# A change to a kernel

A Trainium2 kernel in Tile. Each change is traced through the code before it is run; then its result is given, and at the end why.

## The inputs

From the reference program:

~~~python
kernel_name = 'mk_gnn_resnorm_d1_gnn_r8_2b60a8'
~~~

The reference program's inputs, by name, type and shape:

~~~text
x: float32 [1250, 512]
src: int32 [40000]
dst: int32 [40000]
edge_attr_3: float32 [40000, 3]
edge_weight: float32 [40000]
L0_gnn_W1: float32 [128, 128]
L0_gnn_b1: float32 [128]
L0_gnn_W2: float32 [20, 384]
L0_gnn_b2: float32 [384]
L0_gnn_W3: float32 [128, 384]
L0_gnn_b3: float32 [384]
L0_gnn_U: float32 [128, 128]
L0_gnn_V: float32 [128, 128]
L0_gnn_Wu1: float32 [256, 128]
L0_gnn_bu1: float32 [128]
L0_gnn_Wu2: float32 [128, 384]
L0_gnn_bu2: float32 [384]
~~~

## The kernel

This version passes the check below. Parts that the changes do not touch are left out, as marked.

~~~python
import itertools
import math
from contextlib import ExitStack
import numpy as np
import concourse.bass as bass
import concourse.tile as tile
from concourse import mybir
from concourse._compat import with_exitstack
F32 = mybir.dt.float32
F16 = mybir.dt.float16
BF16 = mybir.dt.bfloat16
F32R = mybir.dt.float32r
# ... lines 13 to 16 left out
PSUM = bass.MemoryType.PSUM
P = 128
# ... lines 19 to 21 left out
N_RBF = 20
# ... lines 23 to 26 left out
FEAT = 32
BIAS_ROWS = 65
CARRY = 4
CHUNK = 512
# ... lines 31 to 33 left out
MARGIN = 8
# ... lines 35 to 71 left out
):
    nc = tc.nc
    n_nodes, width = x.shape
    n_edges = src.shape[0]
    NB = -(-n_nodes // P)
# ... lines 77 to 79 left out
    NCP = NGR * CPG
# ... lines 81 to 84 left out
    sh.n_nodes, sh.width, sh.n_edges, sh.NB, sh.tail = n_nodes, width, n_edges, NB, tail
    sh.NCH, sh.NGR, sh.NCP = NCH, NGR, NCP
    const = ctx.enter_context(tc.tile_pool(name="const", bufs=1))
# ... lines 88 to 94 left out
    front = front_scope.enter_context(tc.tile_pool(name="front", bufs=1))
    ps_front = front_scope.enter_context(tc.tile_pool(name="ps_front", bufs=1, space=PSUM))
    front_scope.enter_context(tc.manual_schedule())
    full = n_edges // CHUNK
    rest = n_edges - full * CHUNK
# ... lines 100 to 125 left out
        for _ in range(n):
# ... lines 127 to 226 left out
        turn_tiles(ps.tile([P, TPC, P], F32, name="tp", bufs=bufs), t, col, per, to)
# ... lines 228 to 238 left out
    def turn_s(blocks):
        tp = ps_front.tile([P, 4 * P], F32, name="xs", bufs=2)
# ... lines 241 to 246 left out
    def inner_layer(s_t, blocks):
        step = blocks[1] - blocks[0]
# ... lines 249 to 254 left out
    sh.bias = const.tile([BIAS_ROWS, V + 2 * C], BF16, name="bias")
# ... lines 256 to 259 left out
        for row in range(32, BIAS_ROWS, 32):
# ... lines 261 to 267 left out
        for room, blocks in enumerate(((1, 2, 3, 4), (5, 6, 7, 8), (0, 9)))
# ... lines 269 to 289 left out
    ends = front.tile([NCP, 2], F32)
# ... lines 291 to 342 left out
def load_nodes(engine, sh, to, first, end, cols, at=0):
# ... lines 344 to 369 left out
    nc.scalar.activation(wave, turn, AF.Sin, scale=TWO_PI)
# ... lines 371 to 383 left out
def second_table(tc, sh):
    nc = tc.nc
    NB, width, x1, ident = sh.NB, sh.width, sh.x1, sh.ident
    with tc.tile_pool(name="upd1", bufs=1) as one, tc.tile_pool(
        name="upd2", bufs=1
    ) as two, tc.tile_pool(name="ps_upd", bufs=1, space=PSUM) as ps_upd:
# ... lines 390 to 395 left out
        for b in range(NB):
            tp = ps_upd.tile([P, 4, P], F32, name="tp", bufs=2)
# ... lines 398 to 413 left out
            vv_p = ps_upd.tile([P, 3, C], F32)
# ... lines 415 to 424 left out
        for b in range(NB):
            np_ = ps_upd.tile([P, P], F32, name="tp", bufs=2)
# ... lines 427 to 441 left out
            row = two.tile([P, width], F32)
# ... lines 443 to 455 left out
def normalize(tc, sh, pool, row, y, low, high, node):
    nc = tc.nc
    stats = pool.tile([P, 6], F32, name="stats")
    nc.vector.bn_stats(stats, row)
    moments = pool.tile([P, 2], F32, name="moments")
    nc.vector.bn_aggr(moments, stats)
    scale = pool.tile([P, 1], F32, name="scale")
# ... lines 463 to 470 left out
def first_table(tc, sh):
    nc = tc.nc
    NB = sh.NB
    with tc.tile_pool(name="node1", bufs=1) as one, tc.tile_pool(
        name="node2", bufs=2
    ) as two, tc.tile_pool(name="ps_node", bufs=2, space=PSUM) as ps_node:
        s_t = one.tile([C, NB * P], F32)
        h_t = one.tile([C, NB * P], F32)
        for b0 in range(0, NB, 4):
            n = min(4, NB - b0)
            cols = slice(b0 * P, (b0 + n) * P)
            tp = ps_node.tile([P, 4 * P], F32)
# ... lines 483 to 492 left out
            table_row(nc, sh, pp, b, two.tile([P, V + 2 * C], F32, name="row"))
# ... lines 494 to 501 left out
def windowed(tc, sh):
    nc = tc.nc
    NB, NGR, NCH, width = sh.NB, sh.NGR, sh.NCH, sh.width
# ... lines 505 to 507 left out
    BANK = 512
    EPG = TPC * CPG
    CASTS = 2
# ... lines 511 to 521 left out
    NT = len(batches)
# ... lines 523 to 540 left out
    with tc.tile_pool(
        name="msg", bufs=4
    ) as pool, tc.manual_schedule(), ExitStack() as banks:
# ... lines 544 to 553 left out
        eps = pool.tile([P, 1], F32, name="eps", bufs=1)
# ... lines 555 to 600 left out
        def work():
            return ps_work.tile([P, BANK], F32, name="work")
# ... lines 603 to 626 left out
        def make_turns(g, n, part):
# ... lines 628 to 635 left out
            elif part in (1, 2):
                for k in range(part - 1, min(part, n)):
                    cols = slice(k * N_RBF * EPG, (k + 1) * N_RBF * EPG)
# ... lines 639 to 665 left out
        def turn_basis(g):
            tp = work()
# ... lines 668 to 705 left out
        def distances(t):
            g, i = batches[t]
            onehots[t] = pool.tile([P, CPG, P], F16, name="one", bufs=3)
            for j in tiles(g, i):
                e = g * EPG + i * CPG + j
                nc.scalar.activation(
                    onehots[t][:, j, :], number[:, :P], AF.Abs, bias=low[:, e : e + 1]
                )
        def mark_sources(t):
            g, i = batches[t]
            for j in tiles(g, i):
                e = g * EPG + i * CPG + j
                one = onehots[t][:, j, :]
                nc.scalar.activation(
                    one, one, AF.Relu, scale=less[:, e : e + 1], bias=worth[:, e : e + 1]
# ... lines 721 to 723 left out
        def new_banks(name, sizes):
# ... lines 725 to 727 left out
            return [
                of.tile([P, n, BANK], F32, name=f"{name}_{k}") for k, n in enumerate(sizes)
# ... lines 730 to 732 left out
        def edge_factors(t):
            g, i = batches[t]
            for j in tiles(g, i):
                rows = slice(j * FEAT, j * FEAT + N_RBF + 1)
                made = nc.tensor.matmul(
                    made_in[t][:, j, :V], turned[g][rows, i, :], sh.w2_sb[rows, :],
# ... lines 739 to 741 left out
        def messages(t):
            g, i = batches[t]
            msg = rows_of.pop(t)
# ... lines 745 to 775 left out
        def add_messages(t):
            g, i = batches[t]
            if i == 0:
                aggs[g] = ps_sum.tile([P, width], F32, name="agg")
            agg, msg, js = aggs[g], msgs.pop(t), tiles(g, i)
            for j in js:
                nc.tensor.matmul(
                    agg[j * WIN : (j + 1) * WIN, :], hots[t][:, j, :],
                    msg[:, j, :width], start=(i == 0), stop=False, skip_group_check=True,
                )
            for c in range(3):
                for j in js:
                    nc.tensor.matmul(
                        agg[j * WIN : (j + 1) * WIN, c * C : (c + 1) * C],
                        spread[t][:, j, c, :], msg[:, j, width:],
                        start=False, stop=(i == last_tile(g, j) and c == 2),
                        skip_group_check=True,
                    )
        def count_links(t):
# ... lines 795 to 797 left out
            adj, one, pair, js = adjs[g], onehots.pop(t), pairs.pop(t), tiles(g, i)
            to = adj[:, : PARTS * REACH].rearrange("s (p n) -> s p n", n=REACH)
            if i == 0 and g:
                nc.tensor.matmul(
                    to[:, :, : REACH - GSPAN], ident, passed.pop(g),
                    start=True, stop=False, skip_group_check=True,
                )
            for j in js:
                m = lanes(g, i, j)
                at = j * SHARE
                nc.tensor.matmul(
# ... lines 809 to 811 left out
                    skip_group_check=True,
                )
        def close_group(g):
            agg, rows = aggs.pop(g), group_rows(g)
            if g % 2 == 0:
                assert rows == P
                sums[g] = pool.tile([P, width], F32, name="sums_0", bufs=1)
                nc.scalar.copy(sums[g], agg)
            else:
                own = min(rows, KEPT)
                nc.scalar.copy(sums[g][:own, :], agg[:own, :])
            if g < NGR - 1:
                close_links(g)
            if g % 2 and g + 2 < NGR:
                assert rows == P
                sums[g + 2] = pool.tile([P, width], F32, name="sums_1", bufs=2)
                nc.scalar.copy(sums[g + 2][P - WIN :, :], agg[P - WIN :, :])
        def clear_unused(g):
            rows = group_rows(g)
            if rows < KEPT:
                assert rows == P - WIN
                nc.vector.memset(sums[g][rows:KEPT, :], 0.0)
        def close_links(g):
            adj = links(g)
            if g + 1 < NGR:
                passed[g + 1] = pool.tile([P, PARTS, REACH - GSPAN], F32, name="passed", bufs=1)
                nc.scalar.copy(passed[g + 1], adj[:, :, GSPAN:])
            high = pool.tile([P, PARTS, GSPAN], F32, name="high", bufs=1)
            nc.scalar.activation(
                high, adj[:, :, :GSPAN], AF.Identity, scale=1.0 / PACK, bias=sh.shifts[:, 0:1]
            )
            nc.scalar.activation(kept(g, 1), high, AF.Identity, bias=sh.shifts[:, 1:2])
        def kept(g, h):
            return by_group[:, h, :, g * GSPAN : (g + 1) * GSPAN]
        def low_counts(g):
            nc.vector.scalar_tensor_tensor(
                kept(g, 0), kept(g, 1), -PACK, links(g)[:, :, :GSPAN], op0=ALU.mult, op1=ALU.add
            )
            del adjs[g]
        passed = {}
        def reach(g):
            return tiles(g, 0)[-1] * SHARE + WIN
        def links(g):
            return adjs[g][:, : PARTS * REACH].rearrange("s (p n) -> s p n", n=REACH)[:, :, : reach(g)]
        x1s = {}
        blks = {}
# ... lines 858 to 864 stand in the diff
            )
        node_x = sh.node_x
        def fetch_nodes(b):
            rows = sh.n_nodes + MARGIN - b * P
            nc.gpsimd.memset(node_x[rows // 32 * 32 :, :], 0.0)
            load_nodes(nc.sync, sh, node_x[:, None, :], b, b + 1, slice(0, width), b)
        QUARTER = P // 4
        def fetch_part(b, k):
            low, high, node = places(sh, b)
            first, end = max(low, k * QUARTER), min(high, (k + 1) * QUARTER)
            at_node = node + first - low
            for i, j in by_sixteen(end - first):
# ... lines 877 to 883 left out
        def keep_part(b, k):
            rows = slice(k * QUARTER, (k + 1) * QUARTER)
            after_factors(nc.sync.dma_start(
                resid[b * P + rows.start : b * P + rows.stop, :], sh.h_t[rows, :width]
            ))
        def take_block(b):
            blk, xb = blks.pop(b), node_x
# ... lines 891 to 895 left out
            )
            nc.vector.tensor_add(x1[:, V:], xb[:, V:], blk[:, V:])
            x1s[b] = x1
        def keep_rest(b):
            both = sh.h_t[:, :width]
            nc.vector.tensor_add(both, x1s[b], node_x)
            if b == NB - 1:
                rest[b] = both
# ... lines 904 to 910 stand in the diff
                )
            x_t = pool.tile([P, 4, P], F32, name="x_t", bufs=1)
            nc.scalar.copy(x_t.rearrange("p i n -> p (i n)"), tp)
            upd[b] = [x_t]
        def times_u(b):
            x_t = upd[b][0]
            vu_p = work() if b < NB - 1 else ps_sum.tile([P, BANK], F32, name="adj")
            for i in range(3):
                nc.tensor.matmul(
                    vu_p[:, i * C : (i + 1) * C], x_t[:, i, :], sh.u_sb, start=True, stop=True,
                )
            vu = pool.tile([P, V], F32, name="vu", bufs=1)
            nc.scalar.copy(vu, vu_p[:, :V])
# ... lines 924 to 930 stand in the diff
                )
            square = pool.tile([P, V], F32, name="square", bufs=1)
            nc.scalar.activation(square, vv_p[:, :V], AF.Square)
            vv = vv_p[:, :V]
            if b < NB - 1:
                vv = pool.tile([P, V], F32, name="vv", bufs=1)
                nc.scalar.copy(vv, vv_p[:, :V])
            upd[b].extend((vv, square))
        def over_parts(out, flat, first):
            parts = flat.rearrange("p (c k) -> p k c", k=3)
            for k in range(3):
                lhs, rhs = (parts[:, k, :], ident) if first else (ident, parts[:, k, :])
                nc.tensor.matmul(out, lhs, rhs, start=(first and k == 0), stop=(k == 2))
        def add_parts(b):
            flat = upd[b].pop()
            total = pool.tile([P, C], F32, name="s1", bufs=1)
            nc.vector.tensor_reduce(
                total, flat.rearrange("p (c k) -> p c k", k=3), AX.X, ALU.add
            )
            upd[b].append(total)
        def lengths(b):
            square = upd[b].pop()
            tp = work()
            if b in by_vector:
                nc.tensor.transpose(tp[:, :P], square, ident)
            else:
                over_parts(tp[:, :P], square, True)
            upd[b].append(tp)
        def ready_root():
            nc.scalar.activation(rooted, quarter, AF.Sqrt)
        def ready_curve():
            nc.scalar.activation(rooted, quarter, AF.Silu)
        def root(b):
            tp = upd[b].pop()
            n_t = pool.tile([C, P], F32, name="n_t", bufs=1)
            nc.scalar.activation(n_t, tp[:, :P], AF.Sqrt)
            upd[b].append(n_t)
        def hidden(b):
            x_t, vu, vv, n_t = upd[b]
            hp = work()
# ... lines 971 to 973 left out
        def curve(b):
            hp = upd[b][0]
            h_t = pool.tile([C, P], F32, name="h_t", bufs=1)
            nc.scalar.activation(h_t, hp[:, :P], AF.Silu, bias=sh.bu1_sb)
            upd[b] = upd[b][1:] + [h_t]
        def layer(out, h_t, h, stop):
            bias = sh.bias[:, V + h * C : V + (h + 1) * C]
            nc.tensor.matmul(out, sh.ones_r, bias, start=True, stop=False)
            nc.tensor.matmul(out, h_t, sh.wu2_sb[:, h, :], start=False, stop=stop)
        def factors(b):
            vu, vv, h_t = upd[b]
            sp = work()
            if b == NB - 1:
                nc.tensor.matmul(sp[:, : 2 * C], sh.ones_r, sh.bias[:, V:], start=True, stop=False)
# ... lines 988 to 994 left out
            upd[b].append(sp)
            if b < NB - 2:
                keep_scale(b)
        def keep_scale(b):
            sp = upd[b].pop()
            s1 = pool.tile([P, C], F32, name="s1", bufs=1)
            nc.scalar.copy(s1, sp[:, :C])
            upd[b].append(s1)
        def factors_of_s(b):
            upd[b][0] = layer_of_s(upd[b][0])
        def layer_of_s(h_t):
            sp = work()
            layer(sp[:, :C], h_t, 1, True)
            return sp
        def scale_row(b):
            vu, vv, h_t, s1 = upd[b]
            row = x1s[b][:, :V]
            nc.vector.tensor_mul(
                row.rearrange("p (c k) -> p c k", k=3),
# ... lines 1014 to 1016 left out
        def dot_ahead(b):
# ... lines 1018 to 1021 left out
            nc.vector.tensor_reduce(
                dot, prod.rearrange("p (c k) -> p c k", k=3), AX.X, ALU.add
# ... lines 1024 to 1036 left out
        def end_row(b):
            h_t, prod = upd.pop(b)
            s = x1s[b][:, V:]
            if b == NB - 1:
# ... lines 1041 to 1043 left out
                ended.append(
# ... lines 1045 to 1050 left out
            sp = work()
            layer(sp[:, :C], h_t, 1, False)
            over_parts(sp[:, :C], prod, False)
            nc.scalar.copy(x1s[b][:, V:], sp[:, :C])
        def part_row(b, k):
            cols = slice(0, width if b < NB - 1 else V)
            to = upper[:, b, cols]
            if k == 0:
                nc.scalar.copy(to, x1s[b][:, cols])
            else:
                nc.vector.tensor_sub(lower[:, b, cols], x1s[b][:, cols], to.bitcast(F32))
        accs, rest, ended = {}, {}, []
        KEPT_APART = 4
        in_factors = (1, 3, 5, 2)
        out_banks = {}
# ... lines 1066 to 1074 stand in the diff
            return to.rearrange("p h f -> p (h f)").rearrange("p (n f) -> p n f", f=width)
        def rows_from(ap, first, n):
            return ap[first * P : (first + n) * P, :].rearrange("(n p) f -> p n f", p=P)
        def load_begun(first):
# ... lines 1079 to 1086 stand in the diff
        def load_rest():
            to = five_rows()
            nc.sync.dma_start(to[:, :KEPT_APART, :], rows_from(resid, 0, KEPT_APART))
            for b in range(KEPT_APART):
                rest[b] = to[:, b, :]
        def add_begun(bs):
            for b in bs:
                for part in partial.pop(b):
                    behind_rows(nc.gpsimd.tensor_add(rest[b], rest[b], part))
        def behind_rows(made):
            if ended:
                tc.add_manual_dep(
                    made.ins, ended[0].ins.name, sync,
                    reason="so that DVE ends the last rows with no other engine at its ports",
                )
        casts = {}
        def cast_counts(copy, name, bufs, size, blocks):
            to = pool.tile([P, size, P], F32R, name=name, bufs=bufs)
            n = 0
            for begin, end, b, wide in blocks:
                m = (end - begin) * wide
                view = counts[:, begin:end, b * P : (b + wide) * P]
                if wide > 1:
                    assert end == begin + 1
                    view = view.rearrange("s a (b n) -> s (a b) n", n=P)
                cast = copy(to[:, n : n + m, :], view)
                behind_rows(cast)
                for k in range(m):
                    casts[(begin, b + k) if wide > 1 else (begin + k, b)] = to[:, n + k, :]
                n += m
        def products(acc, b, first, end, start, stop):
            for a in range(first, end):
                for k, rows in enumerate((upper, lower)):
                    nc.tensor.matmul(
                        acc, casts[a, b], rows[:, a, :],
                        start=(start and a == first and k == 0),
                        stop=(stop and a == end - 1 and k == 1),
                    )
        begun, partial = {}, {}
        def begin_out(chain, a):
            b, begin, end = chain
            if a == begin:
                accs[b] = ps_sum.tile([P, BANK], F32, name="begun")
            products(accs[b], b, a, a + 1, a == begin, a == end - 1)
            if a == end - 1 and b < NB - 2:
                copy_begun(b, chain)
# ... lines 1133 to 1139 stand in the diff
        def store_begun(chain, to):
            n = row_order.index(chain)
            nc.sync.dma_start(spilled[n * P : (n + 1) * P, :], to)
        def join_rest(chain):
            to = rest.pop(chain[0])
            nc.vector.tensor_add(to, to, sh.h_t[:, :width])
            store_begun(chain, to)
        def join_kept(b):
            nc.gpsimd.tensor_add(rest[b], rest[b], sh.h_t[:, :width])
        def add_out(b, first, end):
            new = b not in accs
# ... lines 1151 to 1188 stand in the diff
                    sh.out[node + i : node + j, cols], row[low + i : low + j, cols]
                )
        last_step = {}
        for t, (g, _) in enumerate(batches):
            last_step[g] = t
        first, early, late, dve, mid, amid = {}, {}, {}, {}, {}, {}
        def at(when, step, rank, fn, *args):
            when.setdefault(step, []).append((rank, fn, args))
        for g in range(NGR):
            end = last_step[g] + 1
            at(early, end, 0, close_group, g)
            if g == NGR - 1:
                at(dve, end - 4, 9, clear_unused, g)
                at(early, end, 0.3, close_links, g)
# ... lines 1203 to 1209 stand in the diff
                at(early, t, 5, mark_sources, t + 1)
        for g in range(1, NGR, 2):
            base, n = 4 * g - 4, min(2, NGR - g)
            if base:
                at(amid, base - 3, 4, make_turns, g, n, 0)
            else:
                at(dve, 0, 4, make_turns, g, n, 0)
            at(dve, max(0, base - 2), 5, make_turns, g, n, 1)
            at(dve, base - 1 if base else 1, 6, make_turns, g, n, 2)
            at(*((early, base + 1, 5.5) if base else (dve, 1, 7)), make_turns, g, n, 3)
            at(amid, base + 2, 5, make_basis, g)
            at(first, base + 3, 1, turn_basis, g)
            if n > 1:
                at(amid, base + 4, 4, make_basis, g + 1)
                at(early, base + 5, 1, turn_basis, g + 1)
        begins, ends = [], {}
        for b in range(NB):
            begin = last_step[2 * b + 1] + 1
            begins.append(begin)
            if b < NB - 1:
                assert begin == 8 * b + 8
                at(late, begin, 1, sum_block, b, 0)
                at(first, begin + 1, 1, sum_block, b, 1)
                links_at = (
                    (dve, 1, 1, take_block), (dve, 2, 6, keep_rest), (early, 3, 6, turn_nodes),
                    (early, 4, 1, times_u), (late, 4, 1, times_uv), (late, 5, 1, lengths),
                    (first, 6, 3, root), (late, 6, 1, hidden), (first, 7, 1, curve),
                    (late, 7, 1, factors), (dve, 8, 1, scale_row), (dve, 9, 3, dot_row),
                )
                last = (early, 10, 6)
                if b == NB - 2:
                    links_at = (
                        (dve, 1, 1, take_block), (dve, 2, 6, keep_rest), (early, 2, 1, turn_nodes),
                        (early, 3, 1, times_u), (late, 3, 1, times_uv), (late, 4, 1, lengths),
                        (early, 5, 6, root), (early, 6, 1, hidden), (early, 6, 6, curve),
                        (first, 8, 5, factors), (first, 8, 6, keep_scale), (first, 8, 7, scale_row),
                        (first, 8, 8, dot_row), (early, 8, -1, factors_of_s),
                    )
                    last = (early, 8, -0.8)
                elif b == NB - 3:
                    last = (late, 10, 1)
            else:
                at(early, begin, 0.1, sum_block, b, 0)
                at(early, begin, 0.35, sum_block, b, 1)
                links_at = (
                    (dve, 0, 3, take_block), (dve, 2, 4, keep_rest), (early, 1, 6, turn_nodes),
                    (early, 2, 1, times_uv), (late, 2, 1, times_u), (late, 3, 1, lengths),
                    (first, 4, 3, root), (early, 4, 1, hidden), (first, 5, 1, curve),
                    (early, 5, 1, factors), (dve, 6, 1, scale_row),
# ... lines 1259 to 1261 left out
            if b in by_vector:
                if b < NB - 1:
                    at(first, begin + 4, 0, add_parts, b)
                    at(early, begin + 8, -0.9, add_parts, b)
                else:
                    at(dve, begin + 2, 3, add_parts, b)
                    at(dve, begin + 2, 3.5, dot_ahead, b)
            if b < NB - 1:
                for k in range(4):
                    at(mid, begin - 5 + k, 1, fetch_part, b, k)
            else:
                at(dve, begin - 3, 9, fetch_nodes, b)
            if b < KEPT_APART:
                for k in range(4):
                    at(mid, begin + 7 + k // 2, 2, keep_part, b, k)
            for when, step, rank, fn in links_at:
                at(when, begin + step, rank, fn, b)
            when, step, rank = last
            if begin + step < NT:
                ends[b] = end = begin + step
                at(when, end, rank, end_row, b)
                parts = (first, end + 1, 2), (dve, end + 1, 6)
            else:
                ends[b] = end = begin + step
                at(when, end, rank, end_row, b)
                parts = ((dve, end - 1, 2),)
            if b == NB - 3:
                parts = parts[0], (dve, NT - 1, 5)
            if b == NB - 2:
                parts = (early, NT, 0.5), (dve, NT, 7)
            for k, (when, step, rank) in enumerate(parts):
# ... lines 1293 to 1299 stand in the diff
        for b, _, end in sorted(chains):
            begun[b] = end
        units = [(chain, a) for chain in chains for a in range(*chain[1:])]
        slots = (
            (0, early), (0, late), (1, late), (2, early), (2, late), (3, early), (3, late),
            (4, early), (4, late), (5, late), (6, late), (7, early), (7, late), (7, late),
        )
        after = 0
        free_slots = [(8 * c + step, when) for c in range(3, NB) for step, when in slots]
        for chain, a in units:
            ready = max(ends[a] + 2, last_step[2 * chain[0] + 1] + 3, after)
            while free_slots[0][0] < ready:
                free_slots.pop(0)
            step, when = free_slots.pop(0)
            if a == chain[1]:
                block = (a, chain[2], chain[0], 1)
                at(dve, step - 1, 9, cast_counts, nc.scalar.copy, "cast", CASTS, NB - 1, [block])
            at(when, step, 8, begin_out, chain, a)
# ... lines 1318 to 1374 stand in the diff
                fn(*args)
        att_r = sh.att_r
        def turn_u():
            tp = work()
            nc.tensor.transpose(tp[:, :C], sh.u_sb, ident)
            ut = pool.tile([C, P], F32, name="n_t", bufs=1)
            nc.scalar.copy(ut, tp[:, :C])
            upd["ut"] = ut
        def make_uv():
            tp = work()
            nc.tensor.matmul(tp[:, :C], upd.pop("ut"), sh.v_sb, start=True, stop=True)
            nc.scalar.copy(uv_sb, tp[:, :C])
        at(late, 1, 1, turn_u)
        at(late, 2, 1, make_uv)
        def turn_attr(k, tp):
            sh.turn_tiles(tp, att_r, k, 3, sh.attr[:, :, :, k])
# ... lines 1391 to 1402 left out
        ps_sum = banks.enter_context(tc.tile_pool(name="ps_sum", bufs=1, space=PSUM))
        [eb] = new_banks("eb", [CPG])
        made_in.update({t: eb for t in range(NT - 3)})
        all_links = ps_sum.tile([P, BANK], F32, name="adj")
        fades_at = spare_columns(all_links)
        turn_basis(0)
        for k in range(3):
            to = (
                ps_sum.tile([P, BANK], F32, name=("agg", "begun")[k]) if k < 2 else work()
# ... lines 1412 to 1414 left out
        for g in range(1 + FADES, NGR, FADES):
            at(early, 4 * g - 3, 6, bring_fades, g)
# ... lines 1417 to 1423 left out
        behind = set(amid) - {last + 1 for last in last_step.values()}
        for t in range(max(*first, *early, *late, *dve, *mid) + 1):
            if t < NT:
                messages(t)
            if t == NT - 4:
                assert all(len(tiles(*batches[u])) == CPG // 2 for u in range(NT - 3, NT))
                made_in[NT - 3], made_in[NT - 2] = new_banks("halves", [CPG // 2] * 2)
                made_in[NT - 1] = made_in[NT - 3]
            if t == NT - 1:
                out_banks.update(zip(in_factors, new_banks("out", [1] * CPG), strict=True))
# ... lines 1434 to 1438 left out
            run(early, t)
# ... lines 1440 to 1444 left out
                gather(t + ahead, made if t + ahead < NT - 2 else None)
            if t in behind:
                count_links(t - 1)
            run(mid, t)
            run(late, t)
            run(dve, t)
        soon_out = 0, 1, 2
        for k, rows in enumerate((upper, lower)):
            for b in soon_out:
# ... lines 1454 to 1471 stand in the diff
def _general(ctx, tc, sh):
    nc = tc.nc
    n_edges, width, NB = sh.n_edges, sh.width, sh.NB
    lane, ident = sh.lane, sh.ident
    nc.vector.memset(sh.xt[:, NB - 1, :], 0.0)
    nc.scalar.dma_start(
        sh.xt[:, : NB - 1, :], sh.x[: (NB - 1) * P, :].rearrange("(b p) f -> p b f", p=P)
# ... lines 1479 to 1481 left out
    EP = max(p for p in range(1, P + 1) if n_edges % p == 0)
    EJ = n_edges // EP
    NG = n_edges // (GROUP * P) + NB
    NT = NG * GROUP
    edges = ctx.enter_context(tc.tile_pool(name="edges", bufs=1))
    sh.bu2_sb = edges.tile([P, 2, C], F32, name="bu2_sb")
    for h, first in ((0, 0), (1, 2 * C)):
# ... lines 1489 to 1498 left out
    sort_pool = sort_scope.enter_context(tc.tile_pool(name="sort", bufs=1))
# ... lines 1500 to 1505 left out
    assert EJ <= sh.NGR * TPC * CPG
    weight_e = sh.weight.rearrange("p g t -> p (g t)")[:EP, :EJ]
    nc.sync.dma_start(weight_e, sh.edge_weight.rearrange("(p j) -> p j", p=EP))
    before = edges.tile([P, P], F32)
    diff = sort_pool.tile([P, P], I32)
    nc.gpsimd.iota(diff, pattern=[[1, P]], base=0, channel_multiplier=-1)
    nc.vector.tensor_scalar(before, diff, 0.0, None, op0=ALU.is_gt)
# ... lines 1513 to 1538 left out
    assert EJ <= width
    mine = sh.nodes[:EP, : NB * EJ].rearrange("p (b j) -> p b j", b=NB)
    upto = sort_pool.tile([EP, NB, EJ], F32)
    for b in range(NB):
        nc.vector.tensor_scalar(mine[:, b, :], blk_i, float(b), None, op0=ALU.is_equal)
        nc.vector.tensor_tensor_scan(
            upto[:, b, :], ones[:EP, :EJ], mine[:, b, :], 0.0, op0=ALU.mult, op1=ALU.add
        )
    total = sort_pool.tile([EP, NB], F32)
    nc.vector.tensor_copy(total, upto[:, :, EJ - 1])
    start = edges.tile([P, NB], F32)
    end = edges.tile([P, NB], F32)
    first = sort_pool.tile([EP, NB], F32)
    with tc.tile_pool(name="ps_sort", bufs=1, space=PSUM) as ps_sort:
        rows_before = ps_sort.tile([EP, NB], F32)
        nc.tensor.matmul(rows_before, before[:EP, :EP], total, start=True, stop=True)
        count = ps_sort.tile([P, NB], F32)
        nc.tensor.matmul(count, ones[:EP, :P], total, start=True, stop=True)
        groups_i = edges.tile([P, NB], I32)
        nc.vector.tensor_scalar(groups_i, count, float(GROUP * P - 1), None, op0=ALU.add)
# ... lines 1559 to 1563 left out
        nc.vector.tensor_tensor_scan(end, ones[:, :NB], groups, 0.0, op0=ALU.mult, op1=ALU.add)
        nc.vector.tensor_sub(start, end, groups)
        nc.vector.tensor_scalar(
            first, start[:EP, :], float(GROUP * P), -1.0, op0=ALU.mult, op1=ALU.add
        )
        nc.vector.tensor_add(first, first, rows_before)
    for b in range(NB):
        nc.vector.scalar_tensor_tensor(
            upto[:, b, :], upto[:, b, :], first[:, b : b + 1], mine[:, b, :],
            op0=ALU.add, op1=ALU.mult,
        )
    slot = sort_pool.tile([EP, EJ], F32)
    nc.vector.tensor_reduce(slot, upto.rearrange("p b j -> p j b"), AX.X, ALU.add)
# ... lines 1577 to 1583 left out
    nc.vector.scalar_tensor_tensor(row_i, lane_i, float(NT), tile_i, op0=ALU.mult, op1=ALU.add)
    scatters = []
    for j in range(EJ):
# ... lines 1587 to 1594 left out
        scatters.append(st)
    keep = edges.tile([P, NG], F32)
    nc.vector.tensor_scalar(keep, group_no, start[:, 0:1], None, op0=ALU.not_equal)
    for b in range(1, NB):
        nc.vector.scalar_tensor_tensor(
            keep, group_no, start[:, b : b + 1], keep, op0=ALU.not_equal, op1=ALU.mult
        )
    last_f = edges.tile([P, NB], F32)
    nc.vector.tensor_scalar(last_f, end, -1.0, float(P), op0=ALU.add, op1=ALU.mult)
    last_i = edges.tile([P, NB], I32)
    nc.vector.tensor_scalar(last_i, last_f, sh.part, None, op0=ALU.add)
# ... lines 1606 to 1617 left out
    with tc.tile_pool(name="rbf", bufs=2) as rbf:
# ... lines 1619 to 1633 left out
        for step in range(NT + LAG):
# ... lines 1635 to 1650 left out
                    aggs[g] = ps_agg.tile([P, width], F32, name="agg")
# ... lines 1652 to 1666 left out
    with tc.tile_pool(name="msg", bufs=4) as pool, tc.tile_pool(
        name="ps_agg", bufs=2, space=PSUM
    ) as ps_agg, tc.tile_pool(name="ps_eb", bufs=4, space=PSUM) as ps_eb, tc.tile_pool(
        name="ps_bt", bufs=2, space=PSUM
    ) as ps_bt, tc.manual_schedule():
        basis_t, ebs, msgs = {}, {}, {}
        def turn_basis(g):
            tp = ps_bt.tile([P, P], F32, name="tp")
# ... lines 1675 to 1679 left out
        def edge_factors(t):
# ... lines 1681 to 1684 left out
            rows = slice(i * FEAT, i * FEAT + N_RBF + 1)
# ... lines 1686 to 1688 left out
        def begin1(t, rows_t):
# ... lines 1690 to 1695 left out
            for k in range(3):
                nc.scalar.activation(
                    along[:, k * C : (k + 1) * C], msg[:, V + C :], AF.Copy,
                    scale=slots[:, t, k : k + 1],
# ... lines 1700 to 1722 left out
    with tc.tile_pool(name="fin", bufs=3) as pool, tc.tile_pool(
# ... lines 1724 to 1763 left out
~~~

## The check

Each version is built for the chip and then run in the instruction-level simulator with its race detector on. The run must end, and the outputs must be finite and agree with the reference within bounds. A version can fail by a data race, a semaphore race, a deadlock, NaN or inf, wrong values, a read of memory that it has not written, or a refusal by the build. The simulator fills memory that was never written with NaN and refuses most reads of bytes that still belong to an earlier tile. Tile gives a tile its slot at its first write; tiles of one tag take their slots in the order in which the code first writes them, while other ready work may be reordered; a deadlock over slots is found when the kernel is built.

## Change 1, to the kernel above

~~~diff
--- before.py
+++ after.py
@@ -858,7 +858,7 @@
         def sum_block(b, k):
             if k == 0:
                 blks[b] = (
-                    work() if b < NB - 1 else ps_sum.tile([P, BANK], F32, name="begun")
+                    work() if b < NB - 1 else ps_sum.tile([P, BANK], F32, name="agg")
                 )
             nc.tensor.matmul(
                 blks[b], sh.sel[:, k, :], sums.pop(2 * b + k), start=(k == 0), stop=(k == 1)
@@ -904,7 +904,7 @@
         upd = {}
         by_vector = NB - 2, NB - 1
         def turn_nodes(b):
-            tp = work() if b < NB - 1 else ps_sum.tile([P, width], F32, name="agg")
+            tp = work() if b < NB - 1 else ps_sum.tile([P, width], F32, name="adj")
             for i in range(4):
                 nc.tensor.transpose(
                     tp[:, i * P : (i + 1) * P], x1s[b][:, i * C : (i + 1) * C], ident
@@ -924,7 +924,7 @@
             upd[b].insert(1, vu)
         def times_uv(b):
             x_t = upd[b][0]
-            vv_p = work() if b < NB - 1 else ps_sum.tile([P, BANK], F32, name="begun")
+            vv_p = work() if b < NB - 1 else ps_sum.tile([P, BANK], F32, name="agg")
             for i in range(3):
                 nc.tensor.matmul(
                     vv_p[:, i * C : (i + 1) * C], x_t[:, i, :], uv_sb, start=True, stop=True,
@@ -1066,9 +1066,11 @@
         def accumulator(b):
             if b in in_factors:
                 return out_banks[b][:, 0, :]
+            if b == NB - 2:
+                return out_banks[in_factors[0]][:, 0, :]
             if b == NB - 1:
                 return work()
-            name = {0: "agg", 7: "agg", 6: "adj", 8: "adj", 4: "begun"}[b]
+            name = {0: "begun", 7: "begun", 6: "adj", 4: "agg"}[b]
             return ps_sum.tile([P, width], F32, name=name)
         def five_rows():
             to = next(rooms)
@@ -1079,8 +1081,8 @@
             to = five_rows()
             nc.sync.dma_start(to, rows_from(spilled, first, 5))
             for k in range(5):
-                b = row_order[first + k][0]
-                if b < KEPT_APART:
+                b, at_first, _ = row_order[first + k]
+                if b < KEPT_APART or at_first:
                     partial.setdefault(b, []).append(to[:, k, :])
                 else:
                     rest[b] = to[:, k, :]
@@ -1133,7 +1135,7 @@
         def copy_begun(b, chain=None):
             to = pool.tile([P, width], F32, name="begun", bufs=1)
             nc.scalar.copy(to, accs.pop(b))
-            if b < KEPT_APART:
+            if b < KEPT_APART or chain is not None and chain[1]:
                 store_begun(chain, to)
             else:
                 rest[b] = to
@@ -1151,38 +1153,49 @@
             if new:
                 accs[b] = accumulator(b)
             products(accs[b], b, first, end, new, end == NB)
-        ending = {}
-        def end_out(b, by_vector):
-            row = rest.pop(b)
-            nc.vector.tensor_add(row, row, accs.pop(b))
+        joined = set()
+        def join_acc(b):
+            nc.vector.tensor_add(accs[b], accs[b], rest[b])
+            joined.add(b)
+        def end_out(b, moments):
+            row, acc = rest.pop(b), accs.pop(b)
+            total = acc
+            if b not in joined:
+                nc.vector.tensor_add(row, row, acc)
+                total = row
             stats = pool.tile([P, 6], F32, name="stats")
-            nc.vector.bn_stats(stats, row)
-            moments = pool.tile([P, 2], F32, name="moments")
+            nc.vector.bn_stats(stats, total)
             nc.vector.bn_aggr(moments, stats)
-            scale = pool.tile([P, 2], F32, name="scale")
-            nc.scalar.activation(scale[:, 0:1], moments[:, 1:2], AF.Sqrt, bias=eps)
-            if not by_vector:
-                nc.scalar.activation(scale[:, 1:2], moments[:, 0:1], AF.Identity, scale=-1.0)
-            ending[b] = row, scale, moments[:, 0:1]
-        def norm_out(b, queues=()):
-            row, scale, mean = ending.pop(b)
-            nc.vector.reciprocal(scale[:, 0:1], scale[:, 0:1])
-            if not queues:
-                nc.scalar.activation(scale[:, 1:2], scale[:, 1:2], AF.Identity, scale=scale[:, 0:1])
+            return b, row, total
+        def roots_of(n, moments):
+            scale = pool.tile([P, 2, 2], F32, name="scale")
+            nc.scalar.activation(scale[:, :n, 0], moments[:, :n, 1], AF.Sqrt, bias=eps)
+            return scale
+        def norm_out(rows, moments, scale):
+            n = len(rows)
+            nc.vector.reciprocal(scale[:, :n, 0], scale[:, :n, 0])
+            for k, (b, row, total) in enumerate(rows):
+                nc.gpsimd.tensor_scalar(
+                    scale[:, k, 1:2], moments[:, k, 0:1], scale[:, k, 0:1], -1.0,
+                    op0=ALU.mult, op1=ALU.mult,
+                )
+            for k, (b, row, total) in enumerate(rows):
                 nc.scalar.activation(
-                    row, row, AF.Identity, scale=scale[:, 0:1], bias=scale[:, 1:2]
-                )
-            ending[b] = row
+                    row, total, AF.Identity, scale=scale[:, k, 0:1], bias=scale[:, k, 1:2]
+                )
+                store_out(b, row, nc.sync)
+        def norm_last(rows, moments, scale, queues):
+            ((b, row, total),) = rows
+            nc.vector.reciprocal(scale[:, 0, 0:1], scale[:, 0, 0:1])
             n = len(queues)
             for k, queue in enumerate(queues):
                 cols = slice(k * width // n, (k + 1) * width // n)
                 nc.vector.tensor_scalar(
-                    row[:, cols], row[:, cols], mean, scale[:, 0:1],
+                    row[:, cols], total[:, cols], moments[:, 0, 0:1], scale[:, 0, 0:1],
                     op0=ALU.subtract, op1=ALU.mult,
                 )
-                store_out(b, queue, cols)
-        def store_out(b, queue, cols=slice(0, width)):
-            row = ending[b]
+                store_out(b, row, queue, cols)
+        def store_out(b, row, queue, cols=slice(0, width)):
             low, high, node = places(sh, b)
             for i, j in by_sixteen(high - low):
                 queue.dma_start(
@@ -1203,7 +1216,7 @@
             if end + 1 < NT:
                 at(amid, end + 1, 1, low_counts, g)
             else:
-                at(dve, end, 5, low_counts, g)
+                at(dve, end, 2.5, low_counts, g)
         for t in range(NT):
             if t + 1 < NT:
                 at(first, t, 9, distances, t + 1)
@@ -1293,7 +1306,7 @@
                 at(when, step, rank, part_row, b, k)
         chains = (
             (0, 0, 4), (4, 0, 4), (5, 0, 5), (2, 0, 5), (3, 0, 4), (1, 0, 6),
-            (6, 0, 6), (7, 0, 7), (3, 4, 7), (0, 4, 7),
+            (6, 0, 6), (7, 0, 7), (3, 4, 7), (4, 4, 7),
         )
         row_order = sorted(chains)
         assert len(row_order) == 10
@@ -1318,57 +1331,71 @@
             after = step
             if a == chain[2] - 1:
                 after = step + 1
-                if chain[0] >= KEPT_APART:
+                if chain[0] >= KEPT_APART and not chain[1]:
                     join = after + (after % 8 == 1)
                     assert 4 <= join - last_step[2 * chain[0] + 1] <= 11
                     at(dve, join, 1, join_rest, chain)
-        last_chain = (NB - 2, 0, 5)
-        begun[NB - 2] = 5
-        assert after < NT - 5
+        last_chain = (NB - 2, 0, 8)
+        begun[NB - 2] = 8
+        assert after < NT - 5 and ends[7] + 2 == NT - 4
         at(
             dve, NT - 7, 9, cast_counts, nc.scalar.copy, "cast", CASTS, NB - 1,
-            [(0, 5, NB - 2, 1)],
+            [(0, 8, NB - 2, 1)],
         )
         for a, (step, when) in enumerate(
-            ((NT - 6, early),) * 3 + ((NT - 5, early), (NT - 4, early))
+            ((NT - 6, early),) * 3 + ((NT - 5, early),) * 2 + ((NT - 4, early),) * 2
+            + ((NT - 4, late),)
         ):
             at(when, step, 9, begin_out, last_chain, a)
-        at(early, NT - 2, 7, copy_begun, NB - 2)
+        at(early, NT - 3, 6.5, copy_begun, NB - 2)
         at(dve, NT - 2, 10, join_kept, NB - 2)
+        at(
+            dve, NT - 4, 9, cast_counts, nc.scalar.copy, "cast", CASTS, NB - 1,
+            [(begun[0], 8, 0, 1)],
+        )
+        for a, (step, when) in enumerate(
+            ((NT - 3, late), (NT - 2, early), (NT - 2, late), (NT - 1, early)), begun[0]
+        ):
+            at(when, step, 9, add_out, 0, a, a + 1)
         at(early, NT, 0.6, ready_root)
         at(early, NT - 3, 7, ready_curve)
         at(dve, NT - 4, 2, load_rest)
         for step, first_row in (NT - 2, 0), (NT - 1, 5):
             at(dve, step, 8, load_begun, first_row)
-        for when, step, rank, bs in ((dve, NT + 1, 10, (0, 1)), (first, ends[NB - 1], 8, (2, 3))):
-            at(when, step, rank, add_begun, bs)
+        for step, bs in (NT - 1, (0, 1, 2, 3)), (NT, (4,)):
+            at(dve, step, 10, add_begun, bs)
         old = NB - 1
         units = [
-            (2, 5), (5, 5), (1, 6), (2, 6), (5, 6), (1, 7), (2, 7), (3, 7), (5, 7),
-            (0, 7), (1, 8), (2, 8), (0, 8), (3, 8), (5, 8),
+            (2, 5), (1, 6), (5, 5), (3, 7), (1, 7), (2, 6), (2, 7), (5, 6),
+            (0, 8), (1, 8), (2, 8),
         ]
-        ahead_of_last = (0, 1, 2, 3, 5)
-        assert sorted(units) == [(b, a) for b in ahead_of_last for a in range(begun[b], old)]
         spare = (
-            (early, 0, 1), (late, 0, 2), (early, 1, 2), (late, 2, 1), (late, 3, 1),
-            (late, 4, 2), (early, 5, 2), (late, 5, 4),
+            (early, 0, 1), (late, 0, 1), (early, 1, 2), (late, 2, 1), (late, 3, 1),
+            (late, 4, 2), (early, 5, 2), (late, 5, 1),
         )
         left = iter(units)
         for when, step, n in spare:
             for b, a in itertools.islice(left, n):
                 at(when, NT + step, 7, add_out, b, a, a + 1)
         assert next(left, None) is None
+        for when, step, rank, b in (
+            (dve, NT, 2, 0), (dve, NT, 7.5, 1), (dve, NT, 7.6, 2), (dve, NT + 1, 5, 5),
+            (dve, NT + 5, 5, 3),
+        ):
+            at(when, step, rank, join_acc, b)
         copy = nc.gpsimd.tensor_copy
         at(
-            dve, NT + 1, 9, cast_counts, copy, "cast_last", 1, NB + 2,
-            [(old, NB, 0, NB), (begun[7], old, 7, 1)],
-        )
-        for when, step, rank, bs in (
-            (dve, NT - 2, 9, (1, 2, 0)), (dve, NT - 2, 9, (3, 5)), (first, ends[NB - 1], 0, (6, 4)),
-            (first, ends[NB - 1], 9, (old,)), (first, ends[NB - 1], 11, (old - 1,)),
+            dve, NT, 9, cast_counts, copy, "cast_last", 1, NB + 3,
+            [(old, NB, 0, NB), (begun[7], old, 7, 1), (begun[NB - 2], old, NB - 2, 1)],
+        )
+        for when, step, rank, parts in (
+            (dve, NT - 2, 9, ((1, begun[1]), (2, begun[2]))),
+            (dve, NT - 2, 9, ((3, begun[3]), (5, begun[5]), (0, 8))),
+            (first, ends[NB - 1], 0, ((6, begun[6]), (4, begun[4]))),
+            (first, ends[NB - 1], 9, ((old, 0),)),
         ):
-            blocks = [(begun.get(b, 0), old, b, 1) for b in bs]
-            by = nc.scalar.copy if bs == (6, 4) else copy
+            blocks = [(begin, old, b, 1) for b, begin in parts]
+            by = nc.scalar.copy if parts[0][0] == 6 else copy
             at(when, step, rank, cast_counts, by, "cast", CASTS, NB - 1, blocks)
         def run(when, step):
             for _, fn, args in sorted(when.get(step, []), key=lambda task: task[0]):
@@ -1454,18 +1481,23 @@
                 nc.tensor.matmul(
                     accs[b], casts[old, b], rows[:, old, :], start=False, stop=(k == 1)
                 )
-        order = (0, 1, 2, 3, 5, 6, 4, 7, old, old - 1)
-        first_out = {b: begun.get(b, 0) for b in (4, 6, 7, old - 1)} | {3: old, 5: old}
-        out_behind = {0: (3, 5, 6), 1: (4, 7, old), 6: (old - 1,)}
-        for k in range(NB):
-            if k > 1:
-                norm_out(order[k - 2])
-                store_out(order[k - 2], nc.sync)
-            end_out(order[k], k >= NB - 2)
-            for b in out_behind.get(order[k], ()):
-                add_out(b, first_out.get(b, 0), NB)
-        norm_out(order[-2], (nc.sync,))
-        norm_out(order[-1], (nc.scalar, nc.sync))
+        add_out(3, 8, NB)
+        add_out(5, 7, NB)
+        for b in 6, 4:
+            add_out(b, begun[b], NB)
+        out_behind = {1: (7, old), 3: (old - 1,)}
+        before = None
+        for bs in (0, 1), (2, 3), (5, 6), (4, 7), (old,), (old - 1,):
+            moments = pool.tile([P, 2, 2], F32, name="moments")
+            rows = []
+            for k, b in enumerate(bs):
+                rows.append(end_out(b, moments[:, k, :]))
+                if k == 0 and before is not None:
+                    norm_out(*before)
+                    for b in out_behind.get(before[0][-1][0], ()):
+                        add_out(b, begun.get(b, 0), NB)
+            before = rows, moments, roots_of(len(bs), moments)
+        norm_last(*before, (nc.scalar, nc.sync))
 def general(tc, sh):
     with ExitStack() as ctx:
         _general(ctx, tc, sh)
~~~

### Trace

1. The diff, hunk by hunk.
 - `sum_block`: for b = NB-1 the PSUM tag goes from "begun" to "agg".
 - `turn_nodes`: last block goes from "agg" to "adj".
 - `times_uv`: last block goes from "begun" to "agg".
 - `accumulator`: block NB-2 shares the bank of block 1; 0 and 7 take "begun", 6 "adj", 4 "agg".
 - `load_begun` and `copy_begun`: chains with a nonzero start count as partials.
 - End code: `join_acc` adds into PSUM; `end_out`, `roots_of`, `norm_out`, `norm_last` and `store_out` work on pairs.
 - `low_counts` of the last group goes from rank 5 to 2.5.
 - Chain (0, 4, 7) becomes (4, 4, 7).
 - `last_chain` goes from (NB-2, 0, 5) to (NB-2, 0, 8); block 0 gets four `add_out` calls at NT-3 to NT-1; new units, spare slots, joins and cast lists.
 - Final loop: pairs, with `out_behind` reworked.

2. Constants. The room lists (1..4), (5..8), (0, 9) give NB = 10. `assert begin == 8 * b + 8` gives begin 64 for block 7 and 72 for block 8. Block 7 has `last = (late, 10, 1)`, so `ends[7]` = 74. The new assert `ends[7] + 2 == NT - 4` then needs NT = 80, which agrees with 20 groups of four steps.

3. Last-block tags. Does "agg" free in time for `sum_block(9, 0)`? `close_group(19)` reads agg at early, 80, rank 0, and `sum_block` writes at rank 0.1. `take_block(9)` reads it at dve 80, before `times_uv` takes "agg" at early 82. "adj" is read by `low_counts(19)` at dve 80 rank 2.5, before `turn_nodes` at early 81. `times_u` takes "adj" at late 82, after the copy into `x_t`. The order is consistent, so no cycle.

4. Partials. Sorted chains put (0,0,4), (1,0,6), (2,0,5), (3,0,4), (3,4,7) in the first five rows and (4,0,4), (4,4,7), (5,0,5), (6,0,6), (7,0,7) in the second. Row (4,4,7) goes to `partial[4]`, and `rest[4]` comes from the row before it. `add_begun` runs at dve 79 rank 10 for 0 to 3 and dve 80 rank 10 for 4, after both loads at rank 8. `join_rest` skips (4,4,7), whose row `copy_begun` already stored. This closes. The chain lengths match the old ones, and `ready` for (4,4,7) is governed by `ends` and `after`, so `after` is not moved.

5. Cast sizes. (0, 8, 8, 1) fills 8 of 9 places. "cast_last" has 10 + 2 + 1 = 13 = NB + 3. Block 0's cast (4, 8) fills 4. No overrun.

6. The longer `last_chain`. Steps for a = 0..7 are 74, 74, 74, 75, 75, 76, 76 early, then 76 late for a = 7. Each call runs `products`, which reads `rows[:, a, :]` for both rows in `enumerate((upper, lower))`. Who writes those bytes for a = 7 before step 76 late? The writer is `part_row(7, k)`: k = 0 writes `upper`, and k = 1 does `nc.vector.tensor_sub(lower[:, b, cols], ...)`. The default would be `(first, end + 1, 2), (dve, end + 1, 6)`, both at step 75. But these unchanged lines follow:
 `if b == NB - 3:` / `parts = parts[0], (dve, NT - 1, 5)`.
 NB - 3 is 7. So upper[:, 7, :] is written at first 75, and lower[:, 7, :] only at dve 79.

7. Does the old code need lower[7] earlier? Its longest chain (7, 0, 7) stops at a = 6, its last chain at a = 4, and the units with a = 7 start at step 80 or later. There the override was harmless. In the new code `begin_out(last_chain, 7)` reads lower[:, 7, :] at late 76, and `add_out(0, 7, 8)` reads it at early 79, while `run(dve, 79)` comes after early. Both readers precede the only printed writer.

8. Can scheduling repair that? Dependencies follow the code's trace order: the matmul is traced first, so the later `tensor_sub` is ordered behind it as a write after a read. This work is also under `manual_schedule`. No wait can bring the write ahead. Other blocks write other indices of dimension 1, and `part_row(8, 1)` runs at dve 80. Is `upper` also late? No: step 75 precedes 76, and `x1s[7]` ends at 74. The allocation of `lower` is left out, so what lies in its bytes beforehand is not shown. No printed line stores block 7's lower part earlier.

9. Joins. `join_acc` adds an SBUF row into PSUM with one PSUM input; the Trainium skill's PSUM page gives that limit and says VectorE writes leave the written bits alone. Block 3 had `add_out(3, 7, 8)` at early 81, so its bits are set and the later start=False matmuls accumulate on the joined sum. Blocks 0, 1, 2 and 5 likewise have an accumulator before their join: 0 from step 77, 1 late 80, 2 early 80, 5 early 81. This closes.

10. Shared bank of blocks 1 and 8. The last read of `accs[1]` is the activation in `norm_out` for (0, 1), issued during the pair (2, 3). `add_out(8, 8, 10)` comes after `norm_out` of (2, 3). It is the same tile, so the write is ordered behind the read. Block 7's "begun" likewise follows block 0's last read.

11. Units. Spare counts 1+1+2+1+1+2+2+1 = 11 match the 11 units, so the `next(left, None)` assert holds. The new GpSimd `tensor_scalar` uses only SBUF operands.

12. Weighing. Tags, joins and casts close. Step 6 is certain on every schedule: the matmuls for a = 7 of blocks 8 and 0 take lower[:, 7, :] three steps, and part of a step, before it is first written. The simulator should meet a read of bytes not yet written. If the bytes are merely filled, NaN reaches the two blocks' sums, and if they hold older finite data the values go wrong; the first is the most direct outcome.

Verdict before the run: it reads memory that it has not written, or goes out of bounds (chance of passing: 5 in 100).

### Result

The version read memory that it had not written, or went out of bounds.

~~~text
RuntimeError: Attempt to read data for sbuf tensor lower_357 (id: 51) accessed memory that's uninitialized
~~~

## Trying a fix

Steps 6 and 7 found this. The message's `lower_357` is the tile that `products` reads at a = 7 before `part_row(7, 1)` writes it. A repair can write it before late 76; dropping the NB - 3 override cures both readers and keeps the longer chain.

~~~diff
--- before.py
+++ after.py
@@ -1299,6 +1299,4 @@
                 at(when, end, rank, end_row, b)
                 parts = ((dve, end - 1, 2),)
-            if b == NB - 3:
-                parts = parts[0], (dve, NT - 1, 5)
             if b == NB - 2:
                 parts = (early, NT, 0.5), (dve, NT, 7)
~~~

Block 7 falls back to `(dve, end + 1, 6)`, which is step 75: after `end_row` at late 74 and `upper` at first 75, before the matmuls at late 76 and early 79. No tile or count is added. The remaining risk is a fault hidden so far: the second cast list at dve 78 reuses block 0's slot, read until early 79, or a join into PSUM gives wrong sums. The build already passed, so success is likelier. Chance of passing: 77 in 100.

The patched version stopped with an error in the simulator.

~~~text
RuntimeError: Attempt to read from psum tensor begun_5702 but that data is in the middle of an accumulation group. 
~~~

### A second try, on top of the first

The first fault is gone: `lower` is no longer named, and one that it hid shows. The message names a PSUM tile `begun_5702` read inside an open group; it is likely block 0's, from `accumulator(0)`. Its `add_out` calls for a = 4 to 7 pass `stop` as `end == NB`, which is false, yet `join_acc(0)` reads and writes `accs[0]` at dve NT. Only the `soon_out` matmuls close that group. Step 9 passed this by. The joins of 1, 2, 5 and 3 make the same slip: 1 and 2 close with `soon_out`, 3 and 5 in `add_out(3, 8, NB)` and `add_out(5, 7, NB)`. A repair can place each join after its closing matmul. Closing early and resuming with start=False would rest on an unprinted rule, so the timing of the joins, the faulty lines, moves instead.

~~~diff
--- before.py
+++ after.py
@@ -1377,9 +1377,4 @@
                 at(when, NT + step, 7, add_out, b, a, a + 1)
         assert next(left, None) is None
-        for when, step, rank, b in (
-            (dve, NT, 2, 0), (dve, NT, 7.5, 1), (dve, NT, 7.6, 2), (dve, NT + 1, 5, 5),
-            (dve, NT + 5, 5, 3),
-        ):
-            at(when, step, rank, join_acc, b)
         copy = nc.gpsimd.tensor_copy
         at(
@@ -1490,4 +1485,6 @@
             rows = []
             for k, b in enumerate(bs):
+                if b in (0, 1, 2, 3, 5):
+                    join_acc(b)
                 rows.append(end_out(b, moments[:, k, :]))
                 if k == 0 and before is not None:
~~~

All five joins now follow the matmul that passes stop=True, so neither they nor `bn_stats` meet an open group. The sum still stands in PSUM and feeds the final activation, and `rest` is popped only after the join. No tile, slot or bank is added. Blocks 7 and 8 still take the banks of 0 and 1 after the activations that read them. A later fault in the pairwise ending could remain, since no run has reached its end. Chance of passing: 83 in 100.

The patched version passed the check.

The passing run confirms both repairs together: no read of unwritten `lower`, and no join inside an open group. The first patch alone cured its fault, since the next run no longer named `lower`. The second moves all five joins behind the closing matmuls and so gives up their early placement, a part of the change. Only block 0's group had shown the refusal: of the five joined accumulators it alone carries the name "begun". No run tested the other four alone. The patched version was not run on a chip.

## Why change 1 failed

Two rules decide the case. First, a matmul operand must be written earlier in the traced order; no wait can bring a later `tensor_sub` ahead of it. Before the change the late override was protected: `last_chain` stopped at a = 4, and units with a = 7 began at step 80 or later. A chip would be harmed there: the printed order has the matmul multiply whatever bytes that SBUF region held (not run).

Second, the check refuses a read of PSUM data in the middle of an accumulation group, here one whose matmuls do not pass `skip_group_check=True` and that no `stop=True` has closed. Before the change `end_out` read the accumulators only after their last products. The early joins removed that protection. This is stricter than the chip: the Trainium skill's PSUM page allows a synchronised read of a partial sum, and VectorE writes leave the written bits set, so later matmuls would add to the joined sum (not run). The second patch thus meets the check's rule; it orders the joins later than a chip would need.

The trace in hindsight. The trace reached the real first cause; steps 6 and 7 decided it and hold. The 11 units and 13 cast places also agree. Step 1 is loose where it says that `end_out`, `norm_last` and `store_out` work on pairs, since each call takes one block. Step 8 left the allocation of `lower` open because its lines are left out; the message settles that the bytes were uninitialized. Step 9 closed the joins on the written bits and the single PSUM input, but did not ask whether the group was open. The second run stopped on that point, so step 12's "Tags, joins and casts close" was too wide. The patched version bears out the rest as far as the simulator tests it, except step 9's point that later matmuls add to the joined sum: in it no product follows a join on the same accumulator.

To carry over. When an accumulation chain is lengthened or moved earlier, find for each new index the step that writes every operand half, including overrides like the one for `b == NB - 3`, and compare it with the step of the new read. When a read of an accumulator, by VectorE or ScalarE, is moved earlier, also find the matmul that passes `stop=True` and compare the two.
